# A change to a kernel

A Trainium2 kernel in raw Bass. Each change is traced through the code before it is run; then its result is given, and at the end why.

## The inputs

From the reference program:

~~~python
kernel_name = 'mk_vit_tower_cls_d2_tok_img1024_r4_52c7d8'
~~~

The reference program's inputs, by name, type and shape:

~~~text
x: float32 [16, 3, 96, 96]
cls_tok: float32 [1, 1, 256]
L0_tok_W_lin: float32 [256, 768]
L0_tok_b_lin: float32 [256]
L0_tok_class_token: float32 [1, 1, 256]
L0_tok_position_embeddings: float32 [1, 37, 256]
L0_attn_Wq: float32 [256, 1024]
L0_attn_Wk: float32 [256, 1024]
L0_attn_Wv: float32 [256, 1024]
L0_attn_Wg: float32 [256, 1024]
L0_attn_Wa: float32 [256, 16]
L0_attn_ba: float32 [16]
L0_attn_Wo: float32 [1024, 256]
L0_attn_gn_w: float32 [1024]
L0_attn_gn_b: float32 [1024]
L0_ffn_w_q: float32 [256, 512]
L0_ffn_w_k: float32 [256, 512]
L0_ffn_w_gate: float32 [256, 64]
L0_ffn_value_experts: float32 [8, 8, 256, 64]
L0_ffn_output_experts: float32 [8, 8, 64, 256]
L1_attn_key: float32 [512, 2, 256]
L1_attn_value: float32 [512, 2, 256]
L1_attn_mag_q: float32 []
L1_attn_dir_q: float32 [256, 256]
L1_attn_A_q: float32 [8, 256]
L1_attn_B_q: float32 [256, 8]
L1_attn_bias_q: float32 [256]
L1_attn_mag_v: float32 []
L1_attn_dir_v: float32 [256, 256]
L1_attn_A_v: float32 [8, 256]
L1_attn_B_v: float32 [256, 8]
L1_attn_bias_v: float32 [256]
L1_attn_k_w: float32 [256, 256]
L1_attn_k_b: float32 [256]
L1_attn_out_w: float32 [256, 256]
L1_attn_out_b: float32 [256]
L1_ffn_choice_w: float32 [8, 256]
L1_ffn_w1: float32 [8, 256, 512]
L1_ffn_w2: float32 [8, 512, 256]
~~~

## The kernel

This version passes the check below. Parts that the changes do not touch are left out, as marked.

~~~python
from contextlib import ExitStack
import numpy as np
import concourse.bass as bass
from concourse import mybir
F32 = mybir.dt.float32
F32R = mybir.dt.float32r
BF16 = mybir.dt.bfloat16
I32 = mybir.dt.int32
ALU = mybir.AluOpType
ACT = mybir.ActivationFunctionType
AXX = mybir.AxisListType.X
B, S, D = 16, 38, 256
T = B * S
HB, HT = B // 2, T // 2
NP = 36
KC = D // 128
FC0 = 6
GMAX = 114
H0, C0 = 16, 8
# ... lines 20 to 25 left out
GRP = ((0, 114), (114, 114), (304, 114), (418, 114), (228, 76), (532, 76))
# ... lines 27 to 31 left out
EPS = 1e-5
# ... lines 33 to 36 left out
CST = dict(ident=(0, 128), mean=(128, 128), ones=(256, 128), neg_upto=(384, 128), head_sel=(512, H0),
           gn_head=(528, 2), pos_of=(530, S), image_of=(568, 6 * B), iota=(664, CAP), desc=(673, E0),
# ... lines 39 to 43 left out
def psum_order():
    out = []
    add = lambda reader, *name: out.append((name, reader))
    halves = (0, 1)
    def norm(n):
        for hf in halves:
            add("dve", "mean", n, hf)
            add("dve", "meansq", n, hf)
    for hf in halves:
        for mc in range(KC):
# ... lines 54 to 60 stand in the diff
                    add("dve", "v0", c // 4, gi)
            for hf in halves:
                add("dve", "q0", c, hf)
        if 1 <= c <= C0:
            for hf in halves:
                add("act", "pv0", c - 1, hf)
        if c < C0:
            for hf in halves:
# ... lines 69 to 73 left out
        if c >= 2:
            add("dve", "gn_wide", c - 2)
        if c < C0:
            for i in range(3):
                add("act", "decay", c, i)
            for hf in halves:
                for i in range(2):
                    add("dve", "score0", c, 2 * hf + i)
# ... lines 82 to 91 stand in the diff
        for name in ("q1", "k1"):
            for hf in halves:
                add("act", name, c, hf)
    def choose(j):
        for hf in halves:
            add("act", "sel", j, hf)
    def value(j):
        for hf in halves:
# ... lines 100 to 104 left out
    for hf in halves:
# ... lines 106 to 160 left out
    for hf in halves:
# ... lines 162 to 170 left out
    for hf in halves:
        for mc in range(KC):
# ... lines 173 to 181 left out
def pieces():
    out = []
    for c in range(C0):
        if c % 4 == 0:
            out.append((("v0", c // 4), KC * 512))
        out.append((("qkgo", c), 3 * KC * 128 + D))
    qk1 = lambda c: [(("qk1", c), 2 * KC * 128)] if c < C1 else []
    val = lambda c, eq: [(("val", c, eq), KC * 4 * 128)] if c < C1 else []
    out += qk1(0) + val(0, 0) + val(0, 1)
    for c in range(C1):
        out += qk1(c + 1) + val(c + 1, 0) + [(("oexp", c, 0), 4 * D)] + val(c + 1, 1) + [(("oexp", c, 1), 4 * D)]
    return out
# ... lines 194 to 200 stand in the diff
FROM_PE = 4
def build(nc, io):
    with ExitStack() as ctx:
        def sem(name):
            return ctx.enter_context(nc.semaphore(name))
# ... lines 206 to 215 left out
        act_hi, act_lo = act_hl[:, 0], act_hl[:, 1]
# ... lines 217 to 224 left out
        half_b = sb("half_b", [128, C0])
        half_w = sb("half_w", [128, 2, C0])
# ... lines 227 to 231 left out
        ident = cst[:, 0:128]
        def const(name):
            o, n = CST[name]
            return cst[:, o:o + n]
# ... lines 236 to 256 left out
        dora_w = [cut(512, "p (k n) -> p k n", k=KC) for _ in range(2)]
# ... lines 258 to 262 left out
        patches = cut(FC0 * B * NP, "p (k n) -> p k n", k=FC0)
        wlin = cut(FC0 * D, "p (k n) -> p k n", k=FC0)
        cut = Cut(region_x)
        q0, k0 = ([cut(T) for _ in range(2)] for _ in range(2))
        tanh_qk = [cut(HT) for _ in range(4)]
# ... lines 268 to 273 stand in the diff
        decay = by_group(cut(1216))
        att = by_group(cut(1216))
        v0 = [cut(6 * 512, "p (g n) -> p g n", g=6) for _ in range(2)]
        la, la_abs, la_exp, la_ln, cum = (cut(96, "p (g n) -> p g n", g=6) for _ in range(5))
        la_twice = cut(6 * 64, "p (g n) -> p g n", g=6)
        gsum = cut(32)
        gmean, gvar, gstd = cut(4), cut(2), cut(2)
        gwide = cut(2 * 128, "p (x h n) -> p x h n", x=2, h=2)
        gscale, gshift = ([cut(16) for _ in range(2)] for _ in range(2))
        lora = region_x[0:8, cut.at:cut.at + 4 * D]
# ... lines 284 to 342 left out
        loaded = {n: sem(f"loaded_{n}") for n in (
# ... lines 344 to 356 left out
        tiles_filled = sem("tiles_filled")
        act_evac = sem("act_evac")
        dve_evac = sem("dve_evac")
# ... lines 360 to 367 left out
        act_step = sem("act_step")
# ... lines 369 to 372 left out
        tanh_done = sem("tanh_done")
        cum_hi_done = sem("cum_hi_done")
        la_cleared = sem("la_cleared")
# ... lines 376 to 381 stand in the diff
        gn_shifted = sem("gn_shifted")
        gn_gated = sem("gn_gated")
        og_hi_done = sem("og_hi_done")
        og_lo_done = sem("og_lo_done")
        wo_mms = sem("wo_mms")
# ... lines 387 to 415 left out
        def filled(*name):
            return TILE_NO[name] + 1
        def evacuated(*name):
            return READ_NO[name][1]
        def bank(*name):
            return ring[TILE_NO[name] % RING]
        def last_use(n):
# ... lines 423 to 429 stand in the diff
                    "val": ("val", E0 * i + 4 * name[-1] + 3, 1)}[kind]
            return tiles_filled, filled(*last)
        def mask_loads(j):
            return j // MASKS + (j % MASKS >= FROM_PE)
        def part1(parts, i):
            if i < 2:
                return parts[i][0:GMAX, :]
            return parts[2][0:76, 152 * (i - 2):152 * (i - 1)]
        def images(ap, n=HB):
# ... lines 439 to 441 left out
        def _(sp):
            def load(name, dst):
                sp.dma_start(dst, io[name]).then_inc(loaded[name], 16)
# ... lines 445 to 453 left out
            def load_mask(j):
# ... lines 455 to 457 left out
                for par in range(2):
                    row = (2 * c + par) * E0 + e
                    sp.dma_start(chosen[j % MASKS][64 * par:64 * par + 64, :],
                                 onehot_hbm[row:row + 1, :].to_broadcast([64, T])).then_inc(chosen_loaded[j % MASKS], 16)
# ... lines 462 to 499 left out
        def _(pe):
            mm = nc.tensor.matmul
            next_tile = [0]
            def open_tile(*name):
                n = next_tile[0]
                assert PSUM_TILES[n][0] == name, (PSUM_TILES[n], name)
                next_tile[0] += 1
                if n >= RING:
                    before_it, reader = PSUM_TILES[n - RING]
                    if reader == "act":
                        pe.wait_ge(act_evac, evacuated(*before_it))
                    else:
                        pe.wait_ge(dve_evac, evacuated(*before_it))
                return ring[n % RING]
            def norm(n):
                pe.wait_ge(loaded["cst"], 16)
# ... lines 516 to 563 left out
            def project2(name, w, at):
                hf = name[-1]
                p = open_tile(*name)
                for kc in range(KC):
                    last = three(p[:, 0:HT], w, hn2, (slice(None), slice(at + 128 * kc, at + 128 * kc + 128)),
                                 (slice(None), kc, slice(hf * HT, (hf + 1) * HT)), kc == 0, kc == KC - 1)
                last.then_inc(tiles_filled, 1)
            pe.wait_ge(loaded["wa"], 16)
            p = open_tile("la")
            for gi in BY_HALF:
                t0, n = GRP[gi]
                pe.wait_ge(normed, t0 // HT + 1)
                for kc in range(KC):
                    last = mm(p[0:n, gi * 16:gi * 16 + 16], hn[:, kc, t0:t0 + n], wa0[:, kc, :],
# ... lines 578 to 594 stand in the diff
                        for gi, (t0, r) in enumerate(GRP):
                            p = open_tile("v0", c // 4, gi)
                            for kc in range(KC):
                                tok = (slice(None), kc, slice(t0, t0 + r))
                                col512 = (slice(None), slice(512 * kc, 512 * kc + 512))
                                last = three(p[0:r, :], hn2, w, tok, col512, kc == 0, kc == KC - 1)
                            last.then_inc(tiles_filled, 1)
# ... lines 602 to 624 stand in the diff
                if c == 0:
                    pe.wait_ge(la_done, 1)
                    upto = const("neg_upto")
                    for hf in range(2):
                        p = open_tile("cum_t", hf)
                        for gi, (t0, r) in enumerate(GRP):
                            if t0 // HT == hf:
                                o = t0 - hf * HT
                                last = mm(p[0:64, o:o + r], la_twice[0:r, gi, :], upto[0:r, 0:r], start=True, stop=True)
                        last.then_inc(tiles_filled, 1)
                    p = open_tile("cum")
                    for gi, (_, r) in enumerate(GRP):
# ... lines 637 to 649 stand in the diff
                        pe.wait_ge(dve_evac, evacuated("cum_t", 1))
                    halves_t = cum_t[:, :].rearrange("p (f t) -> p f t", f=2)
                    for i in range(3):
                        r = GMAX if i < 2 else 76
                        p = open_tile("decay", c, i)
                        for hd in (2 * c + i,) if i < 2 else (2 * c, 2 * c + 1):
                            sel = head_sel[hd // 8][:, hd % 8, 0:r]
                            if i < 2:
                                out, tok = p[0:r, 0:4 * r], halves_t[:, :, 0:2 * GMAX]
                            else:
                                out, tok = p[0:r, 152 * (hd % 2):152 * (hd % 2) + 152], halves_t[:, :, 2 * GMAX:HT]
# ... lines 661 to 667 stand in the diff
                        for par in range(2):
                            p = open_tile("score0", c, 2 * small + par)
                            for x, (t0, r) in enumerate(GRP[4:] if small else GRP[:4]):
                                last = mm(p[0:r, x * r:(x + 1) * r], k0[c % 2][64 * par:64 * par + 64, t0:t0 + r],
# ... lines 672 to 691 stand in the diff
            for gi in BY_HALF:
                t0, n = GRP[gi]
                pe.wait_ge(normed, 2 + t0 // HT + 1)
                for kc in range(KC):
                    last = mm(p[0:n, gi * 64:gi * 64 + 64], hn[:, kc, t0:t0 + n], wgate1[:, kc, :],
# ... lines 697 to 705 left out
            def score1(c, i):
                pe.wait_ge(act_evac, evacuated("k1", c, 1))
                par, small = i % 2, i // 2
# ... lines 709 to 763 left out
            def weighted_values(c):
                pe.wait_ge(dve_evac, evacuated("vt1", c, 1))
                pe.wait_ge(act_evac, evacuated("pt1", c, 2))
                for hf in range(2):
                    p = open_tile("pv1", c, hf)
                    for par in range(2):
                        for gi, (t0, r) in enumerate(GRP):
                            if t0 // HT == hf:
                                big = gi < 4
# ... lines 773 to 942 left out
            for e in range(E3 + 1):
# ... lines 944 to 954 left out
                if e >= 1:
                    m = 2 * e - 1
                    pe.wait_ge(mlp_loaded[m % 6], 16 * (m // 6 + 1))
                    pe.wait_ge(act_evac, evacuated("hid", e - 1, 1))
# ... lines 959 to 974 left out
            pe.wait_ge(act_evac, evacuated("scatter_t", 1))
            for hf in range(2):
                pe.wait_ge(act_evac, evacuated("y_tok", 4 * hf + 3))
# ... lines 978 to 985 left out
        def _(act):
            stepped = [0]
            A = nc.scalar.activation
            def load(name, dst):
                act.dma_start(dst, io[name]).then_inc(loaded[name], 16)
            for fc in range(FC0):
                act.dma_start(wlin[:, fc], io["wlin"][:, fc]).then_inc(wlin_loaded[fc], 16)
            load("vec", vec[:, :])
            load("pos", tokadd[:, :, 1:S])
            load("cst", cst[:, :])
# ... lines 996 to 1002 stand in the diff
                        act.wait_ge(dve_evac, evacuated("tok", hf, KC - 1))
                    elif n == 1:
                        act.wait_ge(wo_added, hf + 1)
# ... lines 1006 to 1011 left out
                    A(sq[:, hf], h[:, :, hf * HT:(hf + 1) * HT], ACT.Square).then_inc(squared, 1)
                def square_mean(hf):
                    act.wait_ge(tiles_filled, filled("mean", n, hf))
                    A(log_var[:, hf], bank("mean", n, hf)[:, 0:HT], ACT.Square).then_inc(mean_squared, 1)
                def log(hf):
                    act.wait_ge(var_done, 2 * n + hf + 1)
                    A(log_var[:, hf], log_var[:, hf], ACT.Ln).then_inc(act_step, 1)
                    stepped[0] += 1
                def root(hf, step):
                    act.wait_ge(act_step, step)
                    if n:
                        act.wait_ge(normed, 2 * (n - 1) + hf + 1)
                    A(rstd[:, hf], log_var[:, hf], ACT.Exp, scale=-0.5).then_inc(rstd_done, 1)
# ... lines 1025 to 1032 left out
            def split(n):
                act.wait_ge(piece_loaded[n % RAW], 16 * (n // RAW + 1))
                if n >= SPLIT:
                    s, v = last_use(n - SPLIT)
                    act.wait_ge(s, v)
                width = PIECES[n][1]
                A(w_hi[:, n % SPLIT, 0:width], raw[:, n % RAW, 0:width], ACT.Copy).then_inc(hi_done, 1)
            def split_norm(n):
                for hf in range(2):
                    act.wait_ge(normed, 2 * n + hf + 1)
                    A(hn_hi[:, :, hf * HT:(hf + 1) * HT], hn[:, :, hf * HT:(hf + 1) * HT],
                      ACT.Copy).then_inc(hn_hi_done, 1)
# ... lines 1045 to 1049 left out
            act.wait_ge(loaded["cst"], 16)
# ... lines 1051 to 1053 left out
            act.wait_ge(loaded["csb"], 16)
# ... lines 1055 to 1062 left out
            last.then_inc(act_step, 1)
            stepped[0] += 1
            act.wait_ge(act_step, stepped[0])
            act.wait_ge(consts_set, 1)
            for r, a, b in ((GMAX, 0, 4), (76, 4, 6)):
                last = A(la_ln[0:r, a:b], la_exp[0:r, a:b], ACT.Ln, bias=one_col[0:r, 0:1])
            last.then_inc(la_ln_done, 1)
            split(3)
            split(4)
            def tanh_qk0(c, name):
                for hf in range(2):
                    i = 2 * (name == "k0") + hf
                    if c:
# ... lines 1076 to 1082 stand in the diff
                    for hf in range(2):
                        if c >= 3:
                            act.wait_ge(og_lo_done, c - 2)
                        act.wait_ge(tiles_filled, filled("pv0", c - 1, hf))
                        A(osb[(c - 1) % 2][:, hf * HT:(hf + 1) * HT], bank("pv0", c - 1, hf)[:, 0:HT],
                          ACT.Copy).then_inc(act_evac, 1)
                    act.wait_ge(act_evac, evacuated("pv0", c - 1, 1))
                    if c >= 2:
                        act.wait_ge(gsq_read, c - 1)
                    A(gsq, osb[(c - 1) % 2], ACT.Square).then_inc(gsq_done, 1)
                if c < C0:
                    tanh_qk0(c, "k0")
                    if c == 0:
                        for hf in range(2):
                            act.wait_ge(tiles_filled, filled("cum_t", hf))
                            A(cum_t[0:64, hf * HT:(hf + 1) * HT], bank("cum_t", hf)[0:64, 0:HT],
                              ACT.Copy).then_inc(cum_hi_done, 1)
                        act.wait_ge(dve_evac, evacuated("cum"))
                    for i in range(3):
                        r = GMAX if i < 2 else 76
                        if c:
                            act.wait_ge(dve_evac, evacuated("score0", c - 1, min(i + 1, 3) if i else 0))
                        act.wait_ge(tiles_filled, filled("decay", c, i))
                        for x in range(4):
                            gi, hd = (x, 2 * c + i) if i < 2 else (4 + x % 2, 2 * c + x // 2)
                            last = A(decay[i][0:r, x * r:(x + 1) * r], bank("decay", c, i)[0:r, x * r:(x + 1) * r],
                                     ACT.Exp, bias=cum[0:r, gi, hd:hd + 1])
                        last.then_inc(act_evac, 1)
                for n in SPLITS0[c]:
                    split(n)
                if c < C0:
                    for hf in range(2):
                        if c >= 3:
                            act.wait_ge(gn_gated, c - 2)
                        act.wait_ge(tiles_filled, filled("g0", c, hf))
                        A(tanh_g[c % 3][:, hf * HT:(hf + 1) * HT], bank("g0", c, hf)[:, 0:HT], ACT.Tanh,
                          scale=0.5).then_inc(act_evac, 1)
                if c >= 2:
                    l = c - 2
                    act.wait_ge(gn_gated, l + 1)
                    if l >= 2:
# ... lines 1124 to 1132 stand in the diff
                last = A(gate[0:r, a:b, :], p[0:r, a * 64:b * 64].rearrange("p (g n) -> p g n", n=64), ACT.Sigmoid)
            last.then_inc(act_evac, 1)
            def project1(c):
                for name, dst in (("q1", q1), ("k1", k1)):
                    for hf in range(2):
                        act.wait_ge(tiles_filled, filled(name, c, hf))
                        A(dst[c % 2][:, hf * HT:(hf + 1) * HT], bank(name, c, hf)[:, 0:HT],
                          ACT.Copy).then_inc(act_evac, 1)
            def exponential(c, i):
                pr = part1(prob1[c % 2], i)
                act.wait_ge(dve_evac, evacuated("score1", c, i))
                A(pr, pr, ACT.Exp, scale=64 ** -0.5).then_inc(exp1_done, 1)
            def choose(j):
                for hf in range(2):
                    act.wait_ge(tiles_filled, filled("sel", j, hf))
                    A(chosen[j][:, hf * HT:(hf + 1) * HT], bank("sel", j, hf)[:, 0:HT],
                      ACT.Copy).then_inc(act_evac, 1)
            def weight1(c, i):
                r, n = (GMAX, 4) if i < 2 else (76, 2)
                act.wait_ge(scale1_done, 4 * c + i + 1)
                p3 = part1(prob1[c % 2], i).rearrange("p (x j) -> p x j", x=n)
                for x in range(n):
# ... lines 1155 to 1162 stand in the diff
                  ACT.Copy).then_inc(onehot_bf_done, 1)
            for j in range(3):
                choose(j)
            split(15)
            for c in range(-1, C1):
                for e in range(E0):
# ... lines 1169 to 1172 left out
                    if c == 0 and e in (1, 3):
                        for kc in range(KC):
                            act.wait_ge(dve_evac, evacuated("dora", e // 2, kc))
# ... lines 1176 to 1180 left out
                    if c < C1 - 1 and e == 6:
# ... lines 1182 to 1186 left out
                        for i in range(3):
# ... lines 1188 to 1191 left out
                            A(prob1t[i][0:r, :], bank("pt1", c + 1, i)[0:r, 0:4 * r], ACT.Copy).then_inc(act_evac, 1)
                    for n in SPLITS1[c].get(e, ()):
                        split(n)
                if c < C1 - 1:
                    for hf in range(2):
# ... lines 1197 to 1199 left out
                        A(gout_hi[:, hf * HT:(hf + 1) * HT].bitcast(F32R), bank("pv1", c + 1, hf)[:, 0:HT],
                          ACT.Copy).then_inc(gout_hi_done, 1)
# ... lines 1202 to 1205 left out
            def keys2(mc, run):
# ... lines 1207 to 1210 left out
                A(kpair[:, mc, quads, 0, :], p, ACT.Identity, bias=kb_even_odd[:, 0, mc:mc + 1],
                  scale=col("even"))
                A(kpair[:, mc, quads, 1, :], p, ACT.Identity, bias=kb_even_odd[:, 1, mc:mc + 1],
                  scale=col("odd")).then_inc(act_evac, 1)
# ... lines 1215 to 1217 left out
            for i in range(8):
                act.wait_ge(dve_evac, evacuated("score2", i // 4, i % 4))
                A(prob2[i], prob2[i], ACT.Exp, scale=HD2 ** -0.5).then_inc(exp2_done, 1)
                if i == 0:
                    keys2(1, 1)
            for mc in range(KC):
                for qd in range(4):
# ... lines 1225 to 1231 left out
                    A(o, p[:, :, 0, :], ACT.Copy, scale=col("even")).then_inc(o2_even_done, 1)
# ... lines 1233 to 1259 left out
        def _(dve):
            V = nc.vector
            stepped = [0]
            def settle(ins):
                ins.then_inc(dve_step, 1)
                stepped[0] += 1
                dve.wait_ge(dve_step, stepped[0])
            def norm(n, position_major=False):
                for hf in range(2):
# ... lines 1269 to 1278 left out
                    V.tensor_scalar(v, v, 0.0, EPS, ALU.max, ALU.add).then_inc(var_done, 1)
# ... lines 1280 to 1290 left out
            dve.wait_ge(loaded["vec"], 16)
            dve.wait_ge(loaded["pos"], 16)
# ... lines 1293 to 1312 left out
            def split_norm(n):
                for hf in range(2):
                    half = slice(hf * HT, (hf + 1) * HT)
                    dve.wait_ge(hn_hi_done, 2 * n + hf + 1)
                    V.tensor_tensor(hn_lo[:, :, half], hn[:, :, half], hn_hi[:, :, half].bitcast(F32),
                                    ALU.subtract).then_inc(hn_lo_done, 1)
# ... lines 1319 to 1324 left out
            dve.wait_ge(loaded["rows"], 16)
# ... lines 1326 to 1337 left out
            def v_tiles(quad, some=range(6)):
                for gi in some:
                    r = GRP[gi][1]
                    dve.wait_ge(tiles_filled, filled("v0", quad, gi))
                    V.tensor_copy(v0[quad][0:r, gi, :], bank("v0", quad, gi)[0:r, :]).then_inc(dve_evac, 1)
            v_tiles(0, range(2))
            dve.wait_ge(la_ln_done, 1)
            dve.wait_ge(la_cleared, 1)
            for r, a, b in both:
                for o in (0, 32):
                    last = V.scalar_tensor_tensor(la_twice[0:r, a:b, o:o + 16], la[0:r, a:b, :], 0.0, la_ln[0:r, a:b, :],
# ... lines 1349 to 1355 stand in the diff
                    for i in range(4):
                        name, hf = ("q0", "k0")[i // 2], i % 2
                        dst = (q0, k0)[i // 2][c % 2]
                        dve.wait_ge(tanh_done, 4 * c + i + 1)
                        V.scalar_tensor_tensor(dst[:, hf * HT:(hf + 1) * HT], tanh_qk[i], 1.0,
                                               bank(name, c, hf)[:, 0:HT], ALU.add, ALU.mult).then_inc(dve_evac, 1)
                if c == 0:
                    for hf in range(2):
                        dve.wait_ge(cum_hi_done, hf + 1)
                        low = cum_t[32:48, hf * HT:(hf + 1) * HT]
                        V.tensor_tensor(low, bank("cum_t", hf)[32:48, 0:HT], low.bitcast(F32),
                                        ALU.subtract).then_inc(dve_evac, 1)
# ... lines 1368 to 1372 left out
                if c >= 2:
                    l = c - 2
                    dve.wait_ge(tiles_filled, filled("gn_wide", l))
                    p = bank("gn_wide", l)
                    V.tensor_scalar(gscale[l % 2], p[:, 0:16], half_w[:, 0, l:l + 1], None, ALU.mult)
                    V.tensor_scalar(gshift[l % 2], p[:, 16:32], half_w[:, 1, l:l + 1], half_b[:, l:l + 1],
                                    ALU.mult, ALU.add).then_inc(dve_evac, 1)
                    dve.wait_ge(dve_evac, evacuated("gn_wide", l))
                    o = osb[l % 2].rearrange("p (b s) -> p b s", s=S)
                    V.tensor_tensor(o, o, gscale[l % 2].unsqueeze(2).to_broadcast([128, B, S]),
                                    ALU.mult).then_inc(gn_scaled, 1)
                if 1 <= c <= C0:
                    l = c - 1
                    if l:
                        dve.wait_ge(tiles_filled, filled("gn", l - 1))
                    dve.wait_ge(act_evac, evacuated("pv0", l, 1))
                    V.tensor_reduce(gsum[:, 0:16], osb[l % 2].rearrange("p (b s) -> p b s", s=S), AXX, ALU.add)
                    dve.wait_ge(gsq_done, l + 1)
                    V.tensor_reduce(gsum[:, 16:32], gsq.rearrange("p (b s) -> p b s", s=S), AXX,
                                    ALU.add).then_inc(gsq_read, 1)
                if c < C0:
                    for i in range(4):
                        r = GMAX if i < 2 else 76
                        n = 4 * r if i < 2 else 2 * r
                        dve.wait_ge(act_evac, evacuated("decay", c, min(i, 2)))
                        if c:
                            dve.wait_ge(tiles_filled, filled("pv0", c - 1, 1))
                        dve.wait_ge(tiles_filled, filled("score0", c, i))
                        V.scalar_tensor_tensor(part1(att, i), bank("score0", c, i)[0:r, 0:n], 0.25,
                                               part1(decay, i), ALU.mult, ALU.mult).then_inc(dve_evac, 1)
                if c >= 2:
                    l = c - 2
                    dve.wait_ge(gn_shifted, l + 1)
                    if l < C0:
# ... lines 1407 to 1423 stand in the diff
                    dve.wait_ge(og_hi_done, l + 1)
# ... lines 1425 to 1440 stand in the diff
                last.then_inc(wo_added, 1)
            dve.wait_ge(wo_added, 2)
            norm(1)
            split_norm(1)
            dve.wait_ge(act_evac, evacuated("gate1"))
            for r, a, b in both:
# ... lines 1447 to 1449 left out
                settle(V.tensor_reduce(flat(gmax), eight(gate), AXX, ALU.max))
# ... lines 1451 to 1459 left out
            def score1(c, i):
# ... lines 1461 to 1467 left out
                V.tensor_tensor(part1(prob1[c % 2], i).rearrange("p (x j) -> p x j", x=n), p3,
                                nm.unsqueeze(2).to_broadcast([r, n, r]), ALU.add).then_inc(dve_evac, 1)
            def weights1(c, i):
# ... lines 1471 to 1477 left out
                V.tensor_tensor(sm, sm, gmax[0:r, g0_:g1_, 2 * c + i % 2], ALU.mult).then_inc(scale1_done, 1)
            def mask_ready(j):
                if j < FROM_PE:
                    dve.wait_ge(act_evac, evacuated("sel", j, 1))
                else:
                    dve.wait_ge(chosen_loaded[j % MASKS], 32 * mask_loads(j))
            def value(j):
                for hf in range(2):
                    half = slice(hf * HT, (hf + 1) * HT)
                    dve.wait_ge(tiles_filled, filled("val", j, hf))
                    data = bank("val", j, hf)[:, 0:HT]
                    if j % E0 == 0:
                        V.tensor_copy(vt[:, half], data).then_inc(dve_evac, 1)
# ... lines 1491 to 1495 left out
            def values_transposed(c):
                for i, (r, a, b) in enumerate(both):
# ... lines 1498 to 1500 left out
                    V.tensor_tensor(vals[0:r, a:b, :].rearrange("p g (h k) -> p g h k", h=2),
                                    bank("vt1", c, i)[0:r, 0:128 * (b - a)].rearrange("p (g h k) -> p g h k", h=2, k=64),
                                    gmax[0:r, a:b, 2 * c:2 * c + 2].unsqueeze(3).to_broadcast([r, b - a, 2, 64]),
                                    ALU.mult).then_inc(dve_evac, 1)
            def low_half(c):
                for hf in range(2):
                    half = slice(hf * HT, (hf + 1) * HT)
# ... lines 1508 to 1699 left out
            V.tensor_copy(ranks[:, 1:3], ranks[:, 0:1].to_broadcast([128, 2, S])).then_inc(rank_done, 1)
# ... lines 1701 to 1729 left out
        def _(pool):
            G = nc.gpsimd
            G.memset(one_col[:, :], 1.0).then_inc(consts_set, 1)
            G.memset(la_twice, 0.0).then_inc(la_cleared, 1)
            pool.wait_ge(loaded["cst"], 16)
            G.memset(minus_half[:, :], -0.5)
            G.memset(exponents[:, 0:2], 0.5)
            G.memset(exponents[:, 2:4], -1.0).then_inc(consts_set, 1)
            pool.wait_ge(consts_set, 2)
            stepped = [0]
            def settle(ins):
                ins.then_inc(pool_step, 1)
                stepped[0] += 1
                pool.wait_ge(pool_step, stepped[0])
            def split(n):
                width = PIECES[n][1]
                pool.wait_ge(hi_done, n + 1)
                G.tensor_tensor(w_lo[:, n % SPLIT, 0:width], raw[:, n % RAW, 0:width],
                                w_hi[:, n % SPLIT, 0:width].bitcast(F32), ALU.subtract).then_inc(lo_done, 1)
            for n in range(3):
# ... lines 1750 to 1779 stand in the diff
            settle(G.tensor_scalar(fro[:, 6:8], fro[:, 6:8], 1e-8, None, ALU.add))
            settle(G.tensor_tensor(fro[:, 6:8], fro[:, 6:8], exponents[:, 2:4], ALU.pow))
            mags = vec[:, VEC["mag_q"][0]:VEC["mag_q"][0] + 2]
            G.tensor_tensor(fro[:, 8:10], fro[:, 6:8], mags, ALU.mult).then_inc(dora_done, 1)
            for i in range(8):
                pool.wait_ge(rden2_done, i + 1)
                p3 = prob2[i].rearrange("p (x j) -> p x j", j=32)
                G.tensor_tensor(p3, p3, rden2[:, 10 * i:10 * i + 10].unsqueeze(2).to_broadcast([128, 10, 32]),
                                ALU.mult).then_inc(prob2_scaled, 1)
            pool.wait_ge(pick_done, 1)
            G.tensor_tensor(pickw[0:GMAX, :].rearrange("p (a c) -> p a c", c=CAP),
                            pick[0:GMAX, :].rearrange("p (a c) -> p a c", c=CAP),
                            ptt[0:GMAX, 0:128].unsqueeze(2).to_broadcast([GMAX, 128, CAP]),
                            ALU.mult).then_inc(pickw_done, 1)
# ... lines 1794 to 1836 left out
        for hd in range(H1):
# ... lines 1838 to 1857 left out
def lay_out(i):
# ... lines 1859 to 1881 left out
    lora = np.concatenate([g["L1_attn_A_q"], g["L1_attn_B_q"].T, g["L1_attn_A_v"], g["L1_attn_B_v"].T], 1)
# ... lines 1883 to 1908 left out
~~~

## The check

Each version is built for the chip and then run in the instruction-level simulator with its race detector on. The run must end, and the outputs must be finite and agree with the reference within bounds. A version can fail by a data race, a semaphore race, a deadlock, NaN or inf, wrong values, a read of memory that it has not written, or a refusal by the build. The simulator fills memory that was never written with NaN and refuses most reads of bytes that still belong to an earlier tile. The race detector takes semaphore waits and drains, with what follows from them, as order. Queue order serves between TensorE's matmuls and transposes, except in the row-tile case below; on another engine it does not order a compute instruction's write after an earlier compute instruction's read, whatever the distance. It also counts as data races, when nothing orders them, two engines on one PSUM bank and 32-partition quadrant, reads included; two matmuls from different row tiles of one tiling mode into one bank and quadrant; and two Pool instructions in which different Q7 cores both read or both write the same 16 partitions, the cores being counted from each operand's start partition. A wait on an engine's compute instruction covers its earlier compute instructions. Most reads of SBUF or PSUM bytes last written under another tensor's name are refused, padding included.

## Change 1, to the kernel above

~~~diff
--- before.py
+++ after.py
@@ -54,7 +54,7 @@
             add("dve", "tok", hf, mc)
     norm(0)
     add("dve", "la")
-    for c in range(C0 + 2):
+    for c in range(C0):
         if c < C0:
             if c % 4 == 0:
                 for gi in range(6):
@@ -82,10 +82,14 @@
                 add("act", "g0", c, hf)
         if 1 <= c <= C0:
             add("dve", "gn", c - 1)
-        if c == C0:
-            for w in range(2):
-                for kc in range(KC):
-                    add("dve", "dora", w, kc)
+    for hf in halves:
+        add("act", "pv0", C0 - 1, hf)
+    add("dve", "gn", C0 - 1)
+    add("dve", "gn_wide", C0 - 2)
+    add("dve", "gn_wide", C0 - 1)
+    for w in range(2):
+        for kc in range(KC):
+            add("dve", "dora", w, kc)
     norm(1)
     add("act", "gate1")
     def project1(c):
@@ -194,7 +198,7 @@
 PIECES = pieces()
 PIECE_NO = {name: n for n, (name, _) in enumerate(PIECES)}
 FIRST_AT = [sum(w for _, w in PIECES[:n]) for n in range(len(PIECES) + 1)]
-SPLITS0 = {0: (), 1: (5,), 2: (), 3: (6,), 4: (7,), 5: (8,), 6: (9, 10), 7: (11,), 8: (12,), 9: (13,)}
+SPLITS0 = {0: (), 1: (5,), 2: (), 3: (6,), 4: (7,), 5: (8,), 6: (9, 10), 7: (11,), 8: (), 9: ()}
 SPLITS1 = {-1: {2: (16,), 6: (17,)}, 0: {1: (18,), 3: (19,), 5: (20,), 7: (21,)},
            1: {0: (22,), 1: (23,), 3: (24,), 5: (25,), 7: (26,)}, 2: {0: (27,), 2: (28,), 4: (29,)}, 3: {}}
 MASKS = 12
@@ -268,6 +272,7 @@
         tanh_g = [cut(T) for _ in range(3)]
         osb = [cut(T) for _ in range(2)]
         gsq = cut(T)
+        gated = lambda l: osb[l % 2] if l < C0 - 1 else q0[0]
         def by_group(piece):
             return (piece[:, 0:4 * GMAX], piece[:, 4 * GMAX:8 * GMAX], piece[:, 8 * GMAX:8 * GMAX + 4 * 76])
         head_sel = [a[0:FOLD, 2 * T:2 * T + 8 * GMAX].rearrange("p (h j) -> p h j", h=8) for a in (act_hi, act_lo)]
@@ -376,6 +381,9 @@
         sel_set = sem("sel_set")
         gsq_done = sem("gsq_done")
         gsq_read = sem("gsq_read")
+        last_summed = sem("last_summed")
+        last_rstd_done = sem("last_rstd_done")
+        last_shifted = sem("last_shifted")
         gvar_done = sem("gvar_done")
         gwide_done = sem("gwide_done")
         gn_scaled = sem("gn_scaled")
@@ -423,7 +431,7 @@
             name = PIECES[n][0]
             kind, i = name[0], name[1]
             if kind == "qkgo":
-                return wo_mms, i + 1
+                return wo_mms, i + 1 + (i == C0 - 1)
             if kind == "oexp":
                 return expert_mms, E0 * i + 4 * name[2] + 4
             last = {"v0": ("v0", i, 5), "qk1": ("k1", i, 1),
@@ -578,17 +586,46 @@
                               start=(kc == 0), stop=(kc == KC - 1))
             last.then_inc(tiles_filled, 1)
             pe.wait_ge(hn_lo_done, 2)
-            def wo(c):
+            def wo(c, parts=((0, 0), (0, 1), (1, 0), (1, 1)), ready=0):
                 w = piece("qkgo", c)
-                pe.wait_ge(og_lo_done, c + 1)
+                pe.wait_ge(og_lo_done, c + 1 + ready)
                 o = T * (c % 2)
-                for mc in range(KC):
-                    for hf in range(2):
+                for mc, hf in parts:
                         last = three(acc[mc][hf][:, 0:HT], w, (act_hi, act_lo),
                                      (slice(None), slice(768 + 128 * mc, 896 + 128 * mc)),
                                      (slice(None), slice(o + hf * HT, o + (hf + 1) * HT)), c == 0, c == C0 - 1)
-                last.then_inc(wo_mms, 1)
-            for c in range(C0 + 3):
+                return last
+            def weighted0(l):
+                pe.wait_ge(dve_evac, evacuated("v0", l // 4, 5))
+                pe.wait_ge(dve_evac, evacuated("score0", l, 3))
+                for hf in range(2):
+                    p = open_tile("pv0", l, hf)
+                    for par in range(2):
+                        for gi, (t0, r) in enumerate(GRP):
+                            if t0 // HT == hf:
+                                big = gi < 4
+                                a = att[par] if big else att[2]
+                                o = (gi if big else 2 * par + gi - 4) * r
+                                hd = 128 * (l % 4) + 64 * par
+                                last = mm(p[64 * par:64 * par + 64, t0 - hf * HT:t0 - hf * HT + r],
+                                          v0[l // 4][0:r, gi, hd:hd + 64], a[0:r, o:o + r],
+                                          start=True, stop=True)
+                    last.then_inc(tiles_filled, 1)
+            def group_sums(l):
+                pe.wait_ge(gsq_read, l + 1)
+                p = open_tile("gn", l)
+                for x in range(2):
+                    last = mm(p[0:16, 2 * x:2 * x + 2], gsum[:, 16 * x:16 * x + 16], const("gn_head"),
+                              start=True, stop=True)
+                last.then_inc(tiles_filled, 1)
+            def widened(l):
+                pe.wait_ge(gwide_done, l + 1)
+                p = open_tile("gn_wide", l)
+                for x in range(2):
+                    last = mm(p[:, 16 * x:16 * x + 16], gwide[0:16, x].rearrange("p h n -> p (h n)"), ident[0:16, 0:16],
+                              start=True, stop=True)
+                last.then_inc(tiles_filled, 1)
+            for c in range(C0):
                 if c < C0:
                     if c % 4 == 0:
                         w = piece("v0", c // 4)
@@ -602,23 +639,8 @@
                     w = piece("qkgo", c)
                     for hf in range(2):
                         project2(("q0", c, hf), w, 0)
-                if 1 <= c <= C0:
-                    l = c - 1
-                    pe.wait_ge(dve_evac, evacuated("v0", l // 4, 5))
-                    pe.wait_ge(dve_evac, evacuated("score0", l, 3))
-                    for hf in range(2):
-                        p = open_tile("pv0", l, hf)
-                        for par in range(2):
-                            for gi, (t0, r) in enumerate(GRP):
-                                if t0 // HT == hf:
-                                    big = gi < 4
-                                    a = att[par] if big else att[2]
-                                    o = (gi if big else 2 * par + gi - 4) * r
-                                    hd = 128 * (l % 4) + 64 * par
-                                    last = mm(p[64 * par:64 * par + 64, t0 - hf * HT:t0 - hf * HT + r],
-                                              v0[l // 4][0:r, gi, hd:hd + 64], a[0:r, o:o + r],
-                                              start=True, stop=True)
-                        last.then_inc(tiles_filled, 1)
+                if c >= 1:
+                    weighted0(c - 1)
                 if c < C0:
                     for hf in range(2):
                         project2(("k0", c, hf), w, 256)
@@ -637,13 +659,8 @@
                         last = mm(p[0:r, gi * 16:gi * 16 + 16], upto[0:r, 0:r], la_twice[0:r, gi, 0:16],
                                   start=True, stop=True)
                     last.then_inc(tiles_filled, 1)
-                if 2 <= c < C0 + 2:
-                    pe.wait_ge(gwide_done, c - 1)
-                    p = open_tile("gn_wide", c - 2)
-                    for x in range(2):
-                        last = mm(p[:, 16 * x:16 * x + 16], gwide[0:16, x].rearrange("p h n -> p (h n)"), ident[0:16, 0:16],
-                                  start=True, stop=True)
-                    last.then_inc(tiles_filled, 1)
+                if c >= 2:
+                    widened(c - 2)
                 if c < C0:
                     if c == 0:
                         pe.wait_ge(sel_set, 1)
@@ -661,7 +678,7 @@
                             last = mm(out.rearrange("p (f t) -> p f t", f=2), sel, tok, start=True, stop=True)
                         last.then_inc(tiles_filled, 1)
                 if c >= 3:
-                    wo(c - 3)
+                    wo(c - 3).then_inc(wo_mms, 1)
                 if c < C0:
                     pe.wait_ge(dve_evac, evacuated("k0", c, 1))
                     for small in range(2):
@@ -672,20 +689,23 @@
                                           q0[c % 2][64 * par:64 * par + 64, t0:t0 + r], start=True, stop=True)
                             last.then_inc(tiles_filled, 1)
                         project2(("g0", c, small), w, 512)
-                if 1 <= c <= C0:
-                    pe.wait_ge(gsq_read, c)
-                    p = open_tile("gn", c - 1)
-                    for x in range(2):
-                        last = mm(p[0:16, 2 * x:2 * x + 2], gsum[:, 16 * x:16 * x + 16], const("gn_head"),
-                                  start=True, stop=True)
-                    last.then_inc(tiles_filled, 1)
-                if c == C0:
-                    pe.wait_ge(loaded["lora"], 16)
-                    for w in range(2):
-                        for kc in range(KC):
-                            p = open_tile("dora", w, kc)
-                            mm(p[:, 0:D], lora[:, (2 * w) * D + kc * 128:(2 * w) * D + (kc + 1) * 128],
-                               lora[:, (2 * w + 1) * D:(2 * w + 2) * D], start=True, stop=True).then_inc(tiles_filled, 1)
+                if c >= 1:
+                    group_sums(c - 1)
+            weighted0(C0 - 1)
+            wo(C0 - 3, ((0, 0), (0, 1)))
+            group_sums(C0 - 1)
+            widened(C0 - 2)
+            wo(C0 - 3, ((1, 0), (1, 1))).then_inc(wo_mms, 1)
+            widened(C0 - 1)
+            pe.wait_ge(loaded["lora"], 16)
+            for w in range(2):
+                for kc in range(KC):
+                    p = open_tile("dora", w, kc)
+                    mm(p[:, 0:D], lora[:, (2 * w) * D + kc * 128:(2 * w) * D + (kc + 1) * 128],
+                       lora[:, (2 * w + 1) * D:(2 * w + 2) * D], start=True, stop=True).then_inc(tiles_filled, 1)
+            wo(C0 - 2).then_inc(wo_mms, 1)
+            for hf in range(2):
+                wo(C0 - 1, ((0, hf), (1, hf)), ready=hf).then_inc(wo_mms, 1)
             norm(1)
             pe.wait_ge(loaded["gate1"], 16)
             p = open_tile("gate1")
@@ -996,7 +1016,8 @@
             load("rows", rows[:, :])
             load("lora", lora)
             def norm(n):
-                nc.scalar.preload_act_table_set("natural_log_exp_and_others")
+                if n != 1:
+                    nc.scalar.preload_act_table_set("natural_log_exp_and_others")
                 def squares(hf):
                     if n == 0:
                         act.wait_ge(tok_added, 1)
@@ -1076,7 +1097,7 @@
                         act.wait_ge(dve_evac, evacuated(name, c - 1, hf))
                     act.wait_ge(tiles_filled, filled(name, c, hf))
                     A(tanh_qk[i], bank(name, c, hf)[:, 0:HT], ACT.Tanh, scale=0.5).then_inc(tanh_done, 1)
-            for c in range(C0 + 2):
+            for c in range(C0):
                 if c < C0:
                     tanh_qk0(c, "q0")
                 if 1 <= c <= C0:
@@ -1124,9 +1145,33 @@
                         act.wait_ge(wo_mms, l - 1)
                     o = T * (l % 2)
                     A(act_hi[:, o:o + T], osb[l % 2], ACT.Copy).then_inc(og_hi_done, 1)
+            l = C0 - 1
+            for hf in range(2):
+                act.wait_ge(gsq_read, l)
+                act.wait_ge(tiles_filled, filled("pv0", l, hf))
+                if hf == 0:
+                    act.wait_ge(last_summed, 1)
+                A(gsq[:, hf * HT:(hf + 1) * HT], bank("pv0", l, hf)[:, 0:HT], ACT.Square).then_inc(gsq_done, 1)
+            nc.scalar.preload_act_table_set("natural_log_exp_and_others")
+            for hf in range(2):
+                act.wait_ge(last_summed, hf + 1)
+                A(gated(l)[:, hf * HT:(hf + 1) * HT], bank("pv0", l, hf)[:, 0:HT], ACT.Copy).then_inc(act_evac, 1)
+            act.wait_ge(gvar_done, l + 1)
+            A(gstd[0:16, :], gvar[0:16, :], ACT.Ln).then_inc(act_step, 1)
+            stepped[0] += 1
+            act.wait_ge(act_step, stepped[0])
+            A(gstd[0:16, :], gstd[0:16, :], ACT.Exp, scale=-0.5).then_inc(last_rstd_done, 1)
+            act.wait_ge(gn_gated, l)
+            act.wait_ge(wo_mms, l - 2)
+            o = T * ((l - 1) % 2)
+            A(act_hi[:, o:o + T], gated(l - 1), ACT.Copy).then_inc(og_hi_done, 1)
+            act.wait_ge(wo_mms, l - 1)
+            for hf in range(2):
+                act.wait_ge(gn_gated, l + 1 + hf)
+                o = T * (l % 2) + hf * HT
+                A(act_hi[:, o:o + HT], gated(l)[:, hf * HT:(hf + 1) * HT], ACT.Copy).then_inc(og_hi_done, 1)
             norm(1)
             split_norm(1)
-            split(14)
             act.wait_ge(tiles_filled, filled("gate1"))
             p = bank("gate1")
             for r, a, b in ((GMAX, 0, 4), (76, 4, 6)):
@@ -1155,8 +1200,11 @@
                     last = A(p3[:, x], p3[:, x], ACT.Copy, scale=sum1[c % 2][0:r, 4 * i + x:4 * i + x + 1])
                 last.then_inc(prob1_done, 1)
             project1(0)
+            split(12)
+            split(13)
             for i in range(4):
                 exponential(0, i)
+            split(14)
             for hf in range(2):
                 act.wait_ge(tiles_filled, filled("onehot_t", hf))
                 A(onehot_t[0:64, hf * HT:(hf + 1) * HT], bank("onehot_t", hf)[0:64, 0:HT],
@@ -1349,7 +1397,17 @@
                                                   ALU.max, ALU.add)
             last.then_inc(la_done, 1)
             v_tiles(0, range(2, 6))
-            for c in range(C0 + 2):
+            def group_moments(l):
+                dve.wait_ge(tiles_filled, filled("gn", l))
+                if l:
+                    dve.wait_ge(gwide_done, l)
+                V.tensor_copy(gmean[0:16, :], bank("gn", l)[0:16, 0:4]).then_inc(dve_evac, 1)
+                dve.wait_ge(dve_evac, evacuated("gn", l))
+                v = gvar[0:16, :]
+                settle(V.tensor_tensor(v, gmean[0:16, 0:2], gmean[0:16, 0:2], ALU.mult))
+                settle(V.tensor_tensor(v, gmean[0:16, 2:4], v, ALU.subtract))
+                V.tensor_scalar(v, v, 0.0, EPS, ALU.max, ALU.add).then_inc(gvar_done, 1)
+            for c in range(C0):
                 if c < C0:
                     if c == 4:
                         v_tiles(1)
@@ -1407,17 +1465,8 @@
                         dve.wait_ge(act_evac, evacuated("g0", l, 1))
                     V.scalar_tensor_tensor(osb[l % 2], tanh_g[l % 3], 1.0, osb[l % 2], ALU.add,
                                            ALU.mult).then_inc(gn_gated, 1)
-                if 1 <= c <= C0:
-                    l = c - 1
-                    dve.wait_ge(tiles_filled, filled("gn", l))
-                    if l:
-                        dve.wait_ge(gwide_done, l)
-                    V.tensor_copy(gmean[0:16, :], bank("gn", l)[0:16, 0:4]).then_inc(dve_evac, 1)
-                    dve.wait_ge(dve_evac, evacuated("gn", l))
-                    v = gvar[0:16, :]
-                    settle(V.tensor_tensor(v, gmean[0:16, 0:2], gmean[0:16, 0:2], ALU.mult))
-                    settle(V.tensor_tensor(v, gmean[0:16, 2:4], v, ALU.subtract))
-                    V.tensor_scalar(v, v, 0.0, EPS, ALU.max, ALU.add).then_inc(gvar_done, 1)
+                if c >= 1:
+                    group_moments(c - 1)
                 if c >= 2:
                     l = c - 2
                     o = T * (l % 2)
@@ -1425,16 +1474,70 @@
                     dve.wait_ge(gn_gated, l + 1)
                     V.tensor_tensor(act_lo[:, o:o + T], osb[l % 2], act_hi[:, o:o + T].bitcast(F32),
                                     ALU.subtract).then_inc(og_lo_done, 1)
-                if c == C0:
-                    for w in range(2):
-                        dve.wait_ge(loaded[f"dora{w}"], 16)
-                        for kc in range(KC):
-                            dve.wait_ge(tiles_filled, filled("dora", w, kc))
-                            p = bank("dora", w, kc)
-                            V.tensor_tensor(dora_w[w][:, kc, :], dora_w[w][:, kc, :], p[:, 0:D],
-                                            ALU.add).then_inc(dve_evac, 1)
-            dve.wait_ge(wo_mms, C0)
+            def group_factors(l):
+                dve.wait_ge(tiles_filled, filled("gn_wide", l))
+                p = bank("gn_wide", l)
+                V.tensor_scalar(gscale[l % 2], p[:, 0:16], half_w[:, 0, l:l + 1], None, ALU.mult)
+                V.tensor_scalar(gshift[l % 2], p[:, 16:32], half_w[:, 1, l:l + 1], half_b[:, l:l + 1],
+                                ALU.mult, ALU.add).then_inc(dve_evac, 1)
+                dve.wait_ge(dve_evac, evacuated("gn_wide", l))
+            def scaled(l):
+                o = gated(l).rearrange("p (b s) -> p b s", s=S)
+                V.tensor_tensor(o, o, gscale[l % 2].unsqueeze(2).to_broadcast([128, B, S]),
+                                ALU.mult).then_inc(gn_scaled, 1)
+                dve.wait_ge(gn_scaled, l + 1)
+            def shifted(l):
+                o = gated(l).rearrange("p (b s) -> p b s", s=S)
+                V.tensor_tensor(o, o, gshift[l % 2].unsqueeze(2).to_broadcast([128, B, S]),
+                                ALU.add).then_inc(last_shifted, 1)
+            def low_part0(l, parts, ready):
+                o = T * (l % 2)
+                dve.wait_ge(og_hi_done, ready)
+                dve.wait_ge(gn_gated, ready)
+                V.tensor_tensor(act_lo[:, o + parts.start:o + parts.stop], gated(l)[:, parts],
+                                act_hi[:, o + parts.start:o + parts.stop].bitcast(F32), ALU.subtract).then_inc(og_lo_done, 1)
+            l = C0 - 1
+            dve.wait_ge(tiles_filled, filled("gn", l - 1))
             for hf in range(2):
+                mine = slice(HB * hf, HB * hf + HB)
+                dve.wait_ge(tiles_filled, filled("pv0", l, hf))
+                if hf:
+                    dve.wait_ge(gsq_done, l + 2)
+                V.tensor_reduce(gsum[:, mine], bank("pv0", l, hf)[:, 0:HT].rearrange("p (b s) -> p b s", s=S),
+                                AXX, ALU.add).then_inc(last_summed, 1)
+                dve.wait_ge(gsq_done, l + 1 + hf)
+                last = V.tensor_reduce(gsum[:, 16 + HB * hf:16 + HB * hf + HB],
+                                       gsq[:, hf * HT:(hf + 1) * HT].rearrange("p (b s) -> p b s", s=S), AXX, ALU.add)
+            last.then_inc(gsq_read, 1)
+            group_moments(l)
+            group_factors(l - 1)
+            scaled(l - 1)
+            shifted(l - 1)
+            dve.wait_ge(last_shifted, 1)
+            V.scalar_tensor_tensor(gated(l - 1), tanh_g[(l - 1) % 3], 1.0, gated(l - 1), ALU.add,
+                                   ALU.mult).then_inc(gn_gated, 1)
+            dve.wait_ge(act_evac, evacuated("pv0", l, 1))
+            group_factors(l)
+            scaled(l)
+            shifted(l)
+            low_part0(l - 1, slice(0, T), l)
+            dve.wait_ge(last_shifted, 2)
+            dve.wait_ge(act_evac, evacuated("g0", l, 1))
+            for hf in range(2):
+                half = slice(hf * HT, (hf + 1) * HT)
+                V.scalar_tensor_tensor(gated(l)[:, half], tanh_g[l % 3][:, half], 1.0, gated(l)[:, half], ALU.add,
+                                       ALU.mult).then_inc(gn_gated, 1)
+            for hf in range(2):
+                low_part0(l, slice(hf * HT, (hf + 1) * HT), l + 1 + hf)
+            for w in range(2):
+                dve.wait_ge(loaded[f"dora{w}"], 16)
+                for kc in range(KC):
+                    dve.wait_ge(tiles_filled, filled("dora", w, kc))
+                    p = bank("dora", w, kc)
+                    V.tensor_tensor(dora_w[w][:, kc, :], dora_w[w][:, kc, :], p[:, 0:D],
+                                    ALU.add).then_inc(dve_evac, 1)
+            for hf in range(2):
+                dve.wait_ge(wo_mms, C0 + hf)
                 for mc in range(KC):
                     hh = h[:, mc, hf * HT:(hf + 1) * HT]
                     last = V.tensor_tensor(hh, hh, acc[mc][hf][:, 0:HT], ALU.add)
@@ -1750,30 +1853,31 @@
                 split(n)
             split(3)
             split(4)
-            for c in range(C0 + 2):
+            def widen(l):
+                if l:
+                    pool.wait_ge(tiles_filled, filled("gn_wide", l - 1))
+                wide = gstd[0:16, :].unsqueeze(2).to_broadcast([16, 2, 64])
+                G.tensor_scalar(gwide[0:16, 0], wide, 1.0, None, ALU.mult)
+                G.tensor_tensor(gwide[0:16, 1], wide, gmean[0:16, 0:2].unsqueeze(2).to_broadcast([16, 2, 64]),
+                                ALU.mult).then_inc(gwide_done, 1)
+            for c in range(C0):
                 if c >= 2:
                     l = c - 2
                     pool.wait_ge(gn_scaled, l + 1)
                     o = osb[l % 2].rearrange("p (b s) -> p b s", s=S)
                     G.tensor_tensor(o, o, gshift[l % 2].unsqueeze(2).to_broadcast([128, B, S]),
                                     ALU.add).then_inc(gn_shifted, 1)
-                if c < C0:
-                    for n in SPLITS0[c]:
-                        split(n)
-                if 1 <= c <= C0:
+                for n in SPLITS0[c]:
+                    split(n)
+                if c >= 1:
                     l = c - 1
                     pool.wait_ge(gvar_done, l + 1)
                     settle(G.tensor_tensor(gstd[0:16, :], gvar[0:16, :], minus_half[0:16, :], ALU.pow))
-                    if l:
-                        pool.wait_ge(tiles_filled, filled("gn_wide", l - 1))
-                    wide = gstd[0:16, :].unsqueeze(2).to_broadcast([16, 2, 64])
-                    G.tensor_scalar(gwide[0:16, 0], wide, 1.0, None, ALU.mult)
-                    G.tensor_tensor(gwide[0:16, 1], wide, gmean[0:16, 0:2].unsqueeze(2).to_broadcast([16, 2, 64]),
-                                    ALU.mult).then_inc(gwide_done, 1)
-                if c >= C0:
-                    for n in SPLITS0[c]:
-                        split(n)
-            split(14)
+                    widen(l)
+            pool.wait_ge(last_rstd_done, 1)
+            widen(C0 - 1)
+            for n in range(12, 15):
+                split(n)
             split(15)
             pool.wait_ge(fro_done, 1)
             settle(G.tensor_tensor(fro[:, 6:8], fro[:, 4:6], exponents[:, 0:2], ALU.pow))
~~~

### Trace

**Step 1. Hunks in order.**
- `psum_order`: the group loop stops at c=7. The tail becomes pv0 7 (two halves), gn 7, gn_wide 6, gn_wide 7, dora x4, norm(1).
- `SPLITS0`: pieces 12 and 13 leave entries 8 and 9.
- `gated(l)`: osb[l%2] for l<7, q0[0] for l=7.
- Three semaphores: last_summed, last_rstd_done, last_shifted.
- `last_use`: qkgo 7 now needs wo_mms 9.
- PE: wo takes parts and a ready offset; weighted0, group_sums and widened become functions; the tail is reordered.
- ACT: norm(1) drops its preload; new tail with squares, copies, Ln/Exp and act_hi; splits 12 to 14 move later.
- DVE: group_moments extracted; new tail; dora moves to the end; wo_added follows wo_mms 8 and 9.
- Pool: widen extracted; loop shortened; widen(7) after last_rstd_done; splits 12 to 15 afterwards.

**Step 2. Tile order against PE.** In the loop, c=7 opens pv0 6, gn_wide 5, gn 6 as listed. The tail calls `weighted0(C0 - 1)`, `group_sums(C0 - 1)`, `widened(C0 - 2)`, `widened(C0 - 1)`, then dora and `norm(1)`. The `assert PSUM_TILES[n][0] == name` holds. The two wo(5) halves open no ring tile.

**Step 3. Evacuation counts.** READ_NO itself is not printed; assume it counts per reader in list order. DVE evacuates gn 6 (c=7), gn 7, gn_wide 6, gn_wide 7, dora: list order. ACT evacuates g0 7, pv0 7 hf0 and hf1, then gate1: also list order. DVE's reductions of pv0 7 increment last_summed, not dve_evac, so no count shifts.

**Step 4. Do DVE and ACT meet in a pv0 7 bank?** gsq_done is 7 when the tail begins. DVE reduces bank hf0, last_summed=1. ACT squares hf0 only after `act.wait_ge(last_summed, 1)`, giving gsq_done 8. ACT squares hf1 without waiting on DVE, giving 9. DVE touches bank hf1 only after `dve.wait_ge(gsq_done, l + 2)`, which is 9. ACT copies hf0 after last_summed 1 and hf1 after 2. Each bank therefore has one reader at a time, and the final reader is the ACT copy that raises act_evac. A PE reuse through act_evac covers DVE's reads too, since ACT waited for them.

**Step 5. gsq and gsum.** ACT overwrites gsq after gsq_read 7, which comes from l=6. DVE overwrites gsum after `filled("gn", l - 1)`, so PE has read gn 6's sums. Columns are 0:8 and 8:16, then 16:24 and 24:32, out of `cut(32)`. gsq_read becomes 8 on the last reduction and `group_sums(7)` waits for 8.

**Step 6. q0[0] as gated(7).** Its last reader is score0 at c=6, because c=7 uses q0[1]. ACT waits filled pv0 7, which follows those matmuls on PE. DVE's old writes lie before last_summed. It is cut from region_x like osb, so the tensor name is unchanged. DVE reads it after `evacuated("pv0", l, 1)`. Whether a later buffer overlays these columns under an early wait is in left-out lines; printed code does not show one.

**Step 7. Variance and widening.** `group_moments(7)` waits gn 7 and gwide_done 7, so Pool has finished with gmean, gvar and gstd for l=6. ACT waits gvar_done 8, writes gstd by Ln, waits act_step, then Exp with scale -0.5: this is (var+EPS)^-0.5. ACT's overwrite of gstd is after Pool's reads by way of DVE's gwide_done wait. Pool's widen(7) waits last_rstd_done and, inside, filled gn_wide 6, so gwide is free. gmean reaches Pool by gvar_done through ACT. The preload stands before Ln and only Copy, Ln, Exp and Square follow until norm(1) is through, so its missing preload costs nothing.

**Step 8. Tail on DVE.**
- Is tanh_g[0] (l=6) ready without its own wait? DVE waited on decay 7 in act_evac at c=7, later than g0 6 on ACT.
- gscale[0] was last read for l=4 and gshift[0] by Pool; gn_shifted 5 covers both. For gscale[1] and gshift[1], l=5 and gn_shifted 6.
- scaled(6) gives gn_scaled 7, and scaled(7) gives 8, each waited. shifted gives last_shifted 1 and 2, waited before gating.
- gn_gated goes 7, 8, 9; low_part0 waits 7, then 8 and 9.

**Step 9. act_hi and act_lo.** og_hi_done is 6 after the loop. l=6 writes columns 0:608 after `wo_mms, l - 2` =5, so wo(4) has read them. l=7 writes 608:1216 after wo_mms 6, so wo(5) has. act_lo inherits this through og_hi_done 7, 8, 9. PE waits og_lo_done 7 for wo(6), 8 and 9 for wo(7)'s halves. wo_mms runs 5 in the loop, then 6, 7, 8, 9, matching last_use and DVE's `C0 + hf`.

**Step 10. A cycle at the tail?** RING is not printed; take 4 beside the four acc banks. gn_wide 7 reuses pv0 hf0's bank (ACT copied); dora 0,0 reuses hf1's; dora 0,1 gn 7; dora 1,0 gn_wide 6; dora 1,1 gn_wide 7, evacuated by `group_factors(7)`. Nothing there needs DVE's dora adds. wo(6) then needs low_part0(6), which needs ACT's og_hi 7, which needs wo_mms 5. wo(7) needs og_hi 8 and 9, behind wo_mms 6 from the second wo(5) part, issued before widened(7). DVE's dora adds follow; PE norm(1) may wait for them, with wo already done. No cycle.

**Step 11. h updated per half.** DVE adds acc[mc][0] after wo_mms 8 while PE may write acc[mc][1]. Each acc is sliced `[:, 0:HT]`, consistent with one bank each; allocation is left out. ACT's hf0 square waits wo_added 1, which covers DVE's earlier low parts.

**Step 12. Moved splits.** From the list, 12 is val 0 1, 13 is qk1 1, 14 is val 1 0, so project1(0) (piece 10) and val 0 0 (piece 11) are already split. If SPLIT is 5, 14 waits qkgo 7, wo_mms 9, long past. Pool blocks on hi_done 13 to 16, as it formerly blocked at 15 and 16 before the fro work. The residual question is whether SP queues gate1 or dora loads behind a raw slot that only split(12) to split(14) free; those SP lines are left out.

**Step 13. Operands.** tensor_reduce takes one PSUM input, Pool touches only SBUF, and ACT outputs are SBUF. The three new semaphores each have one incrementing engine.

**Step 14. Weighing.** No printed line yields a fault. The riskiest new access is the pv0 7 bank shared by DVE and ACT, closed by `dve.wait_ge(gsq_done, l + 2)` and the last_summed waits. Remaining doubt lies in left-out SP waits and overlays of q0[0]. The forecast is a pass.

Verdict before the run: it passes the check (chance of passing: 75 in 100).

### Result

The version passed the check. It also gave the right result on a Trainium2 chip.

## Why change 1 passed

A near version failed with a data race:

~~~text
PsumBankConflict: PSUM bank conflict (core 0): DVE READ(ring3) and the earlier Activation READ(ring3) both use PSUM bank 3, partitions 0-31, and nothing orders them: the earlier instruction is Activation instruction #217 and engine DVE is only synchronized with Activation instructions through #216.
Prior Instruction I-3856 : ACT Activation wait:S[tiles_filled]>=156 out=[dt.float32@region_x_set+6688:[[20500, 128], [1, 304]]] in=[dt.float32@ring3_set:[[512, 128], [1, 304]], 0, 1, 0] func=ActivationFunctionType.Square  update:S[gsq_done]++1
[cut]
~~~

From that version to this one:

~~~diff
--- before.py
+++ after.py
@@ -1150,4 +1150,6 @@
                 act.wait_ge(gsq_read, l)
                 act.wait_ge(tiles_filled, filled("pv0", l, hf))
+                if hf == 0:
+                    act.wait_ge(last_summed, 1)
                 A(gsq[:, hf * HT:(hf + 1) * HT], bank("pv0", l, hf)[:, 0:HT], ACT.Square).then_inc(gsq_done, 1)
             nc.scalar.preload_act_table_set("natural_log_exp_and_others")
@@ -1500,4 +1502,6 @@
                 mine = slice(HB * hf, HB * hf + HB)
                 dve.wait_ge(tiles_filled, filled("pv0", l, hf))
+                if hf:
+                    dve.wait_ge(gsq_done, l + 2)
                 V.tensor_reduce(gsum[:, mine], bank("pv0", l, hf)[:, 0:HT].rearrange("p (b s) -> p b s", s=S),
                                 AXX, ALU.add).then_inc(last_summed, 1)
~~~

The easiest place to break is the last head pair's `pv0` bank, because DVE now sums it directly while ACT squares the same bank. The rule is in the check and the message: two engines on one PSUM bank and quadrant need an order, reads included. The PSUM page agrees.

The near version lacked both waits. Its message prints a `Square` writing at `region_x_set+6688`. The cuts before `gsq` total 1216 + 1216 + 1216 + 1824 + 1216 = 6688, so this is half 0. The DVE reader is likely the half-0 `tensor_reduce` on `bank("pv0", l, hf)`. For this tile, both had waited only for the fill.

Now `act.wait_ge(last_summed, 1)` puts ACT's half-0 square after DVE's sum. For half 1 the order is turned round: `dve.wait_ge(gsq_done, l + 2)` waits for 9, and seven earlier squares plus two give 9. The ACT copies follow `act.wait_ge(last_summed, hf + 1)`. A version with only one of the two waits was not run.

The opposite orders cannot form a cycle: DVE's half-0 sum needs neither of the two new squares, and of DVE's work after its loop ACT's half-1 square needs only that sum.

The trace in hindsight. The forecast was right, and Step 4 decided it: it traced both orders on the shared banks.

One phrase there is false: "ACT squares hf1 without waiting on DVE". The loop repeats `act.wait_ge(gsq_read, l)`, a DVE count of 7, and that square is queued behind the half-0 wait on `last_summed`. The order found still stands.

Step 10 assumed a ring of 4. The message fits: fill count 156 is tile 155, and 155 mod 4 is 3, `ring3`. Steps 3, 6, 11 and 12 rested partly on left-out lines (`READ_NO`, overlays of `q0[0]`, the accumulators' banks, SP's queue). The pass shows no fault from these in the simulator, and the separate chip run gave the right result.

To carry over. When an engine starts to read a PSUM tile that another engine also reads, check every half for a semaphore order between the two readers, since both waiting for the fill orders neither. Then check that the orders chosen for the halves form no cycle.
